# A change to a kernel

A Trainium2 kernel in raw Bass. Each change is traced through the code before it is run; then its result is given, and at the end why.

## The inputs

From the reference program:

~~~python
kernel_name = 'mk_recurrent_d2_jaxref_r8_7bb7ac'
~~~

The reference program's inputs, by name, type and shape:

~~~text
L0_attn_x: float32 [2, 1024, 128]
L0_attn_Wqkv: float32 [128, 384]
L0_attn_bqkv: float32 [384]
L0_attn_Wproj: float32 [128, 128]
L0_attn_bproj: float32 [128]
L0_ffn_norm_gamma: float32 [128]
L0_ffn_slot_norm_gamma: float32 [128]
L0_ffn_slot_embeds: float32 [8, 64, 128]
L0_ffn_w1: float32 [8, 128, 512]
L0_ffn_b1: float32 [8, 512]
L0_ffn_w2: float32 [8, 512, 128]
L0_ffn_b2: float32 [8, 128]
L1_attn_w_qkv: float32 [384, 128]
L1_attn_b_qkv: float32 [384]
L1_attn_w_out: float32 [128, 128]
L1_attn_b_out: float32 [128]
L1_ffn_wg: float32 [128, 16]
L1_ffn_bg: float32 [16]
L1_ffn_w1: float32 [16, 128, 32]
L1_ffn_b1: float32 [16, 32]
L1_ffn_w2: float32 [16, 32, 128]
L1_ffn_b2: float32 [16, 128]
L1_ffn_gamma: float32 [128]
L1_ffn_beta: float32 [128]
~~~

## The kernel

This version passes the check below. Parts that the changes do not touch are left out, as marked.

~~~python
from contextlib import ExitStack
import concourse.bass as bass
import math
import numpy as np
from concourse import mybir
F32 = mybir.dt.float32
BF16 = mybir.dt.bfloat16
I32 = mybir.dt.int32
ALU = mybir.AluOpType
ACT = mybir.ActivationFunctionType
AX = mybir.AxisListType
P = 128
B, T, E = 2, 1024, 128
NT = B * T // P
TB = T // P
H, D = 16, 8
HG = 4
GB = H // HG
NG = B * GB
SCALE = float(D) ** -0.5
TERMS = 9
KR = TERMS * D
KM = KR + 2
MR = 4 * D
VC = D + 1
VP = 32
QUERY_COPIES = ((0, 0, 2), (2, 0, 3))
KEY_COPIES = ((0, 0, 3), (3, 0, 2), (5, 1, 1), (6, 0, 1))
STORES = 16 * (len(QUERY_COPIES) + len(KEY_COPIES))
NEG = -1.0e30
ONES = float(np.array([0x3F803F80], np.uint32).view(np.float32)[0])
FLOOR = -3.0e38
BANK = 512
LN_EPS = 1e-5
# ... lines 35 to 39 left out
CAP = T // 2
QC = 4
QW = T // QC
ROUNDS = 15
ROUTES = 4
LAST = ((1, 2), (1, 3))
BURST_END = (("hid", NE0 - 1), ("hid1", 1, FC1 - 1), ("hid1", 2, FC1 - 1), ("hid1", 3, FC1 - 1))
UNITS, STEP = [], []
for half in range(2):
    first = 4 * half
# ... lines 50 to 54 left out
    UNITS += [[(first, h, q, 512, 0)] for h in range(HG)]
    STEP.append((len(UNITS), 4, half, [first + 1, first + 3], (0, 384)))
    UNITS += [[(first + 1, h, q + 128, 384, 0), (first + 3, h, q + 384, 128, 384)] for h in range(HG)]
    STEP.append((len(UNITS), 2, half, [first + 2], (0, 256)))
    UNITS += [[(first + 2, h, q + 256, 256, 0), (first + 2, h + 1, q + 256, 256, 256)] for h in (0, 2)]
NU = len(UNITS)
RING = NU // 3
NS = len(STEP)
HALF_END = [max(n for n in range(NS) if STEP[n][2] == half) for half in range(2)]
PATTERN = [[(i, 0, 512)] for i in (4, 5, 6, 7)] + [
    [(2, 0, 256), (3, 0, 256)], [(6, 512, 256), (7, 512, 256)],
    [(1, 0, 128), (3, 256, 128), (5, 512, 128), (7, 768, 128)],
    [(i, P * i, 128) for i in range(4)], [(i, P * i, 128) for i in range(4, 8)]]
NM = 2 * len(PATTERN)
def place(step, head, j):
    first, count = STEP[step][0], STEP[step][1]
    for u in range(first, first + count):
        for piece in UNITS[u]:
            if piece[0] == j and piece[1] == head:
                return u, piece
def summed_steps(unit):
    n, u = divmod(unit, NU)
    return n * NS + next(k for k in range(NS) if u < STEP[k][0] + STEP[k][1]) + 1
HOP, TILING, COLUMN, COLUMN4, LAND, FIRST = 0.2, 0.1, 0.000425, 0.0017, 4.0, 3.0
SHAPE, STAY = {"max": "rows", "pv": "columns", "eo": "halves"}, 10.0
WINDOW, KEEP, REGAIN = 3.4133, 0.48, 0.8
WEIGHT = {"max": 0.25, "shift": 0.25}
ENGINES = ("PE", "ACT", "DVE", "POOL", "SP")
LATER = {"lt": "soft", "lg": "comb"}
GELU = ("hid", "hid1")
COST = {
# ... lines 86 to 101 left out
     "left": (0, "", (("POOL", 1.16),)), "low": (0, "", (("POOL", 1.16),)),
    "xr": (0, "", (("ACT", 1.2),)),
    "store": (0, "", (("SP", 4.0),)), "ldmax": (0, "", (("SP", 1.3),)), "ldexp": (0, "", (("SP", 4.0),)),
    "ldw": (0, "", (("SP", 1.3),)), "ldwA": (0, "", (("SP", 2.0),)), "ldwB": (0, "", (("SP", 2.0),)),
    "ldf1": (0, "", (("SP", 8.0),)), "res": (0, "", (("SP", 0.7),)),
}
def cost(what):
    kind, arg = what[0], what[1:]
    if kind == "max":
        masks = 2 * COLUMN * BANK + TILING + 0.1 if arg[1] // 2 >= 7 else 0.0
        return COLUMN * BANK + masks, "D", (("DVE", 1.2),)
    if kind == "exp":
        return COLUMN * BANK, "A", (("ACT", 0.54),)
    if kind == "pv":
        return COLUMN4 * sum(place(arg[1], 0, j)[1][3] for j in STEP[arg[1]][3]), "", ()
    if kind == "mask":
        return 0, "", (("POOL", 0.16 * STEP[arg[1]][1] * len(STEP[arg[1]][4])),)
    if kind == "sum":
        return 0, "", (("POOL", 1.27) if arg[0] else ("DVE", 0.62),)
    if kind == "add":
        return 0, "", (("DVE", 1.0) if arg in LAST else ("POOL", 2.6),)
    if kind == "norm":
        return 0, "", (("POOL", 0.8) if arg[0] else ("DVE", 0.42),)
    if kind == "root":
        return 0, "", (("DVE", 2.4) if what[1:] == (0, 0) else ("POOL", 2.4),)
    return COST[kind]
def needs(what):
    kind, arg = what[0], what[1:]
# ... lines 130 to 142 left out
        before = (L, c - 1) if c else (L - 1, 3)
# ... lines 144 to 150 left out
    if kind in ("left", "middle", "low"):
# ... lines 152 to 225 left out
        return [("lnstat", L)]
    if kind == "ln":
        return [("lnroot", L)]
    if kind == "ldmax":
        return [("store", n // NG, 2 * (n // GB % 2) + 1), ("store", n // NG, 2 * (n // GB % 2))] + (
            [("max", n - 2, NM - 1)] if n >= 2 else [])
    if kind == "ldexp":
        return [("ldmax", n)] + ([("exp", n - 2, NU - 1)] if n >= 2 else [])
    if kind == "max":
        return [("ldmax", n)]
    if kind == "top":
        return [("max", n, NM - 1)] + ([("halve", n - 2)] if n >= 2 else [])
    if kind == "halve":
        return [("top", n)] + ([("shift", n - 1)] if n else [])
    if kind == "shift":
        return [("halve", n)] + ([("exp", n - 2, NU - 1)] if n >= 2 else []) + ([("exp", n - 1, 0)] if n else [])
    if kind == "exp":
        unit = n * NU + u - RING
        return ([("shift", n), ("ldexp", n)] if u == 0 else []) + (
            [("pv",) + divmod(summed_steps(unit) - 1, NS)] if unit >= 0 else [])
    if kind == "mask":
        return [("exp", n, STEP[u][0] + STEP[u][1] - 1)]
    if kind == "pv":
        start = u in (0, HALF_END[0] + 1)
        return [("mask", n, u) if STEP[u][4] else ("exp", n, STEP[u][0] + STEP[u][1] - 1)] + (
            [("v", n // NG, 2 * (n // GB % 2) + k) for k in range(2)] if u == 0 else []) + (
            [("pvout", n, 0) if u else ("pvout", n - 1, 1)] if start and (n or u) else [])
    if kind == "pvout":
# ... lines 254 to 269 left out
def streams():
    made = []
# ... lines 272 to 283 left out
    made.append([w for u in range(B * NB0) for w in (("disp", u, 0), ("disp", u, 1), ("slot", u))])
# ... lines 285 to 291 left out
    made.append([("silu", L, b) for L in range(2) for b in range(B)])
    made += [[("ldwA",)], [("ldwB",)], [("ldf1",)]]
    made.append([("wg", c) for c in range(4)] + [("logit",), ("es",)] + [("routes", n) for n in range(ROUTES)] + [("rT",)] + [
        w for k in range(ROUNDS) for w in (("count", k), ("total", k))] + [("limit",), ("offs",)])
    made.append([("hid1", c, f) for c in range(4) for f in range(FC1)])
    made.append([("z", c, k) for c in range(4) for k in range(4)])
    made += [[("lnstat", c), ("lnroot", c)] + [("ln", c, k) for k in range(4)] for c in range(4)]
    groups = range(2 * NG)
    made += [[("ldmax", n) for n in groups], [("ldexp", n) for n in groups]]
    made.append([w for n in groups for w in [("max", n, u) for u in range(NM)] + [("top", n)]])
    made += [[("halve", n) for n in groups], [("shift", n) for n in groups]]
    made.append([("exp", n, u) for n in groups for u in range(NU)])
    made.append([("mask", n, s) for n in groups for s in range(NS) if STEP[s][4]])
    made.append([("pv", n, s) for n in groups for s in range(NS)])
    made.append([("pvout", n, half) for n in groups for half in range(2)])
    made.append([("out", n, half) for n in groups for half in range(2)])
    made += [[(kind, L, b, half) for L in range(2) for b in range(B)] for half in range(2) for kind in ("rden", "heads")]
    made.append([("attT", L, c) for L in range(2) for c in range(4)])
    made += [[("proj", L, c), ("add", L, c)] for L in range(2) for c in range(4)]
    made.append([("res", c) for c in range(4)])
    return made
def schedule():
# ... lines 314 to 321 left out
    def lasts(what):
        pe, ring, takers = price[what]
        return pe + sum(us + HOP for _, us in takers) + (LAND if takers and takers[0][0] == "SP" or what[0] == "shift" else 0.0)
    def first(what):
        return "PE" if price[what][0] else price[what][2][0][0]
    def behind(what):
        pe, ring, takers = price[what]
        ends = [lasts(what) + tail[w] for w in users.get(what, ())]
        if follows[what]:
            ends.append(max([pe] + [us for _, us in takers]) + tail[follows[what]])
        return max(ends, default=0.0)
# ... lines 333 to 342 left out
    def run(at, us, weight):
        while us > 1e-9:
            k = int(at / WINDOW)
            while len(granted) <= k:
                granted.append(1.0 if worked[-1] >= (KEEP if granted[-1] == 1.0 else REGAIN) else 0.5)
                worked.append(0.0)
            part = min(us / granted[k], (k + 1) * WINDOW - at + 1e-9)
            worked[k] += part * weight / WINDOW
            us -= part * granted[k]
            at += part
        return at
    held = {}
    order, done, last = [], {}, {what: takers[-1][0] if takers else "PE" for what, (_, _, takers) in price.items()}
# ... lines 356 to 389 left out
        at, what, row = placed
        row.pop()
        order.append(what)
        kind = what[0]
# ... lines 394 to 405 left out
        elif kind in LATER.values():
# ... lines 407 to 410 left out
        done[what] = end
        if kind in GELU:
            burst = None if what in BURST_END else kind
    return order
ORDER = schedule()
CELL, UNIT, NTH = {}, {}, {}
for what in ORDER:
    if cost(what)[1] == "A":
        CELL[what] = len(CELL)
# ... lines 420 to 422 left out
    NTH[what] = 1 + sum(w[:same] == what[:same] for w in NTH)
def summed(n, step):
    return n * NS + step + 1
def refine(eng, own, src, guess, work):
    for n in range(3):
        own.link(eng.tensor_tensor(work, guess, guess, ALU.mult))
        own.link(eng.tensor_tensor(work, work, src, ALU.mult))
        own.link(eng.tensor_scalar(work, work, -0.5, 1.5, ALU.mult, ALU.add))
        last = eng.tensor_tensor(guess, guess, work, ALU.mult)
        if n < 2:
            own.link(last)
    return last
def normalise(eng, src, dst, mv, scale, tiles):
    for t in tiles:
        last = eng.tensor_scalar(dst[:, t, :], src[:, t, :], mv[:, t, 0:1], scale[:, t:t + 1], ALU.subtract, ALU.mult)
    return last
class Chain:
    def __init__(self, eng, sem):
        self.eng, self.sem, self.n = eng, sem, 0
    def link(self, ins):
        self.n += 1
        ins.then_inc(self.sem, 1)
        self.eng.wait_ge(self.sem, self.n)
def wait(eng, sem, value):
    if not isinstance(value, int) or value > 0:
        eng.wait_ge(sem, value)
def block_kernel(nc, a, out):
    ctx = ExitStack()
    with ctx:
        def sb(name, shape, dt=F32):
            return ctx.enter_context(nc.sbuf_tensor(name, shape, dt))
        def sem(name):
            return ctx.enter_context(nc.semaphore(name))
        q_dram = [nc.dram_tensor(f"q_thirds{n}", [B, 5, D, H, T], BF16, kind="Internal").ap() for n in range(2)]
        k_dram = [nc.dram_tensor(f"k_thirds{n}", [B, 7, D, H, T], BF16, kind="Internal").ap() for n in range(2)]
# ... lines 458 to 463 left out
        identb = sb("identb", [P, P], BF16)
# ... lines 465 to 483 left out
        qop = sb("qop", [P, 2, HG, T], BF16)
        kop = sb("kop", [P, 2, HG, T], BF16)
        vals = sb("vals", [P, B, TB, H, VC])
        probs = sb("probs", [P, RING, BANK])
        raw = sb("raw", [P, TB, GB, HG, VC])
        att = sb("att", [P, TB, GB * HG, D])
        attT = sb("attT", [P, 2, BANK])
        outT = sb("outT", [P, 2, BANK])
        rden = sb("rden", [P, TB, GB, HG])
        maxes = sb("maxes", [P, HG, TB, 4])
        top = sb("top", [P, 2, HG, TB])
        shift = sb("shift", [P, 2, HG, TB], BF16)
        shiftT = sb("shiftT", [2 * HG * TB, P], BF16)
        gam0 = sb("gam0", [P, 2])
        b1c = sb("b1c", [P, NE0, HC0])
        count = sb("count", [P, 3])
        pick = sb("pick", [P, 4])
        chosen = sb("chosen", [P, 1], I32)
        tried = sb("tried", [P, 3], I32)
        need = sb("need", [P, 1])
        F = sb("F", [P, 9984])
        xr = F[:, 0:2048].rearrange("p (t e) -> p t e", t=NT)
        dispT = F[:, 2048:4096].rearrange("p (r t) -> p r t", r=2)
# ... lines 507 to 524 left out
        before = F[:, 4480:4608]
# ... lines 526 to 537 left out
        ps = ctx.enter_context(nc.psum_tensor("ps", [P, 8, BANK], F32))
        def bank(n):
            return ps[:, n, :]
        def quarter(n, k):
            return ps[:, n, P * k:P * k + P]
        def two_banks(n):
            return ps[:, n:n + 2, :]
# ... lines 545 to 553 left out
        s_cells_full, s_cells_read = sem("cells_full"), sem("cells_read")
        s_root = sem("second_roots")
        s_stat, s_norm, s_xr = sem("row_moments"), sem("normed"), sem("soft_xr")
        s_embstat, s_emb = sem("slot_moments"), sem("soft_emb")
        s_high, s_left, s_middle, s_low = (sem(w) for w in ("high", "less_high", "middle", "low"))
        s_summed = [sem(f"summed{n}") for n in range(2)]
        s_stored = [sem(f"stored{r}") for r in range(2)]
        s_mload = [sem(f"max_operands{r}") for r in range(2)]
        s_xload = [sem(f"exp_operands{r}") for r in range(2)]
        s_shift_in = [sem(f"shift_in{r}") for r in range(2)]
        s_clear, s_rowtop, s_top, s_masked, s_pv = sem("sums_cleared"), sem("row_tops"), sem("shift_ready"), sem("diagonal_masked"), sem("values_summed")
        s_outT, s_rden, s_heads, s_added = sem("sums_copied"), sem("denominators"), sem("heads_normalised"), sem("x_added")
        s_colmax, s_colsum, s_diag, s_rowmax, s_rsum = sem("column_max"), sem("column_sum"), sem("column_scaled"), sem("row_max"), sem("row_scale")
        s_silu, s_closed = sem("gate_ready"), sem("last_x_added")
        s_logit, s_es, s_route, s_count = sem("logits"), sem("logit_exps"), sem("route"), sem("count")
        s_limit, s_taken, s_lnstat, s_ln = sem("limit"), sem("taken"), sem("z_moments"), sem("z_scaled")
        s_dve, s_pool = sem("vector_own"), sem("pool_own")
        s_out = sem("out_stored")
        block = ctx.enter_context(nc.Block())
        @block.sync
        def _(sp):
# ... lines 575 to 584 left out
            for what in ORDER:
                kind, arg = what[0], what[1:]
                if kind == "store":
# ... lines 588 to 590 left out
                    for n, dram, copies in ((0, q_dram[L], QUERY_COPIES), (1, k_dram[L], KEY_COPIES)):
                        sp.wait_ge(s_low, NTH["low", L, c, n])
                        for a0, first, number in copies:
                            sp.dma_start(dram[b, a0:a0 + number, :, :, span].rearrange("a d h t -> (d h) a t"),
                                         third[:, half, n, first:first + number, :]).then_inc(s_stored[half], 16)
                elif kind == "ldmax":
                    n, = arg
# ... lines 598 to 600 left out
                    if n >= 2:
                        sp.wait_ge(s_units_full, UNIT["max", n - 2, NM - 1] + 1)
                    for dst, dram, a0 in ((qmx, q_dram[L], 0), (kmx, k_dram[L], 3)):
                        sp.dma_start(dst[:, n % 2, :], dram[b, a0:a0 + 4, :, heads, :].rearrange("a d h t -> h (a d) t")
                                     ).then_inc(s_mload[n % 2], 16)
                elif kind == "ldexp":
                    n, = arg
                    r, L, b, heads = n % 2, n // NG, n // GB % 2, slice(n % GB * HG, n % GB * HG + HG)
                    if n >= 2:
                        sp.wait_ge(s_cells_full, CELL["exp", n - 2, NU - 1] + 1)
                    else:
                        sp.wait_ge(s_ones, 2)
                    q_rows = q_dram[L][b, 2:5, :, heads, :].rearrange("a d h t -> (a d) (h t)")
                    k_rows = k_dram[L][b, 0:5, :, heads, :].rearrange("a d h t -> (a d) (h t)")
                    for i in range(3):
                        rows_i = slice(3 * D * i, 3 * D * i + 3 * D)
                        sp.dma_start(qop[rows_i, r, :, :].rearrange("p h t -> p (h t)"), q_rows).then_inc(s_xload[r], 16)
                        sp.dma_start(kop[rows_i, r, :, :].rearrange("p h t -> p (h t)"),
                                     k_rows[D * i:D * i + 3 * D, :]).then_inc(s_xload[r], 16)
                elif kind == "shift":
                    n, = arg
                    sp.wait_ge(s_cells_read, CELL[what] + 1)
                    for part in range(2):
                        sp.dma_start(qop[KR + part:KR + part + 1, n % 2, :, :],
                                     shiftT[HG * TB * part:HG * TB * part + HG * TB, :]).then_inc(s_shift_in[n % 2], 16)
                elif kind == "ldw":
                    e, = arg
                    if e < 4:
                        sp.wait_ge(s_cells_full, CELL["slot", B * NB0 - 1] + 1)
                    else:
                        sp.wait_ge(s_units_full, UNIT["eo", (e - 4) // 2] + 1)
                    sp.dma_start(w1s[:, e % 4, :], a["w1_0"][:, e, :]).then_inc(s_we[e % 4], 16)
                    sp.dma_start(w2s[:, e % 4], a["w2_0"][:, e]).then_inc(s_we[e % 4], 16)
                elif kind == "ldwA":
                    last = UNIT["qk", 0, 3, 1]
                    sp.wait_ge(s_units_read[last % 2], last // 2 + 1)
                    for dst, name in ((wqk, "wqk1"), (wv, "wv1"), (bqk, "bqk1")):
                        sp.dma_start(dst[:], a[name]).then_inc(s_wA, 16)
                elif kind == "ldwB":
                    last = UNIT["proj", 0, 3]
                    sp.wait_ge(s_units_read[last % 2], last // 2 + 1)
                    for dst, name in ((wp, "wp1"), (bpb, "bpb1")):
                        sp.dma_start(dst[:], a[name]).then_inc(s_wB, 16)
                elif kind == "ldf1":
                    sp.wait_ge(s_cells_read, CELL["mix", NT - 1] + 1)
                    for dst, name in ((wg, "wg"), (bgb, "bgb"), (rw1, "rw1"), (rw2, "rw2"), (rb1, "rb1"), (rb2, "rb2"),
                                      (gam1, "gam1"), (bet1, "bet1"), (blocksum, "blocksum"), (before, "before"),
                                      (rank, "rank"), (steps, "steps"), (spread, "spread")):
                        sp.dma_start(dst, a[name]).then_inc(s_f1, 16)
                elif kind == "res":
                    c, = arg
# ... lines 652 to 660 left out
        def _(pool):
# ... lines 662 to 665 left out
            pool.wait_ge(s_ones, 1)
            pool.memset(qop[64:P].rearrange("p r h t -> p (r h t)").bitcast(F32), 0.0).then_inc(s_ones, 1)
            pool.wait_ge(s_ones, 2)
            for what in ORDER:
# ... lines 670 to 675 left out
                elif kind == "left":
                    L, c, n = arg
                    pool.wait_ge(s_summed[L], NTH["sum", L, c, n])
                    pool.wait_ge(s_high, NTH["high", L, c, n])
                    pool.tensor_tensor(rope[:, c % 2, n, :], rope[:, c % 2, n, :], third[:, c % 2, n, 0, :],
                                       ALU.subtract).then_inc(s_left, 1)
                elif kind == "low":
                    L, c, n = arg
                    pool.wait_ge(s_left, NTH["left", L, c, n])
                    pool.wait_ge(s_middle, NTH["middle", L, c, n])
                    pool.tensor_tensor(third[:, c % 2, n, 2, :], rope[:, c % 2, n, :], third[:, c % 2, n, 1, :],
                                       ALU.subtract).then_inc(s_low, 1)
                elif what == ("root", 0, 1):
                    for c in range(2, 4):
# ... lines 690 to 704 left out
                elif kind == "mask":
                    n, step = arg
                    first, number = STEP[step][0], STEP[step][1]
                    slot = first % RING
                    pool.wait_ge(s_cells_read, CELL["exp", n, first + number - 1] + 1)
                    for column in STEP[step][4]:
                        where = probs[:, slot:slot + number, column:column + P]
                        last = pool.affine_select(where, where, [[0, number], [1, P]], ALU.is_ge, 0.0, base=0,
                                                  channel_multiplier=-1)
                    last.then_inc(s_masked, 1)
                elif kind == "halve":
                    n, = arg
                    pool.wait_ge(s_rowtop, n + 1)
                    if n:
                        pool.wait_ge(s_cells_full, CELL["shift", n - 1] + 1)
                    own.link(pool.tensor_copy(shift[:, 0], top[:, n % 2]))
                    pool.tensor_tensor(shift[:, 1], top[:, n % 2], shift[:, 0], ALU.subtract).then_inc(s_top, 1)
                elif kind == "heads":
                    L, b, half = arg
                    four = slice(4 * half, 4 * half + 4)
                    pool.wait_ge(s_rden, NTH["rden", L, b, half])
                    if L or b:
                        pool.wait_ge(s_cells_full, CELL[("attT",) + divmod(4 * L + 2 * b + half - 2, 4)] + 1)
                    pool.tensor_tensor(att[:, four].rearrange("p i g c -> p (i g) c"),
                                       raw[:, four, :, :, 0:D].rearrange("p i g h c -> p (i g h) c"),
                                       rden[:, four].rearrange("p i g h -> p (i g h)").unsqueeze(2).to_broadcast(
                                           [P, 4 * GB * HG, D]), ALU.mult).then_inc(s_heads, 1)
                elif kind == "add" and arg not in LAST:
                    L, c = arg
# ... lines 734 to 755 left out
        def _(act):
            for dst, name, done in ((ident, "ident", s_ident), (wqk, "wqk0", s_wA), (wv, "wv0", s_wA), (bqk, "bqk0", s_wA),
                                    (identb, "identb", s_masks), (maskq, "maskq", s_masks),
                                    (wp, "wp0", s_wB), (bpb, "bpb0", s_wB), (bv, "bv", s_bv)):
                act.dma_start(dst[:], a[name]).then_inc(done, 16)
            for what in ORDER:
                kind, arg = what[0], what[1:]
                at = 4 + CELL.get(what, 0) % 3
                pair = 2 * (UNIT.get(what, 0) % 2)
                if kind == "xT":
                    L, c = arg
                    act.wait_ge(s_cells_full, CELL[what] + 1)
                    act.activation(xnT[:, BANK * c:BANK * c + BANK], bank(at), ACT.Copy).then_inc(s_cells_read, 1)
                elif kind == "xr":
                    c, = arg
# ... lines 771 to 780 left out
                elif kind == "v":
# ... lines 782 to 786 left out
                    act.activation(vals[:, c // 2, 4 * (c % 2):4 * (c % 2) + 4, :, 0:D].rearrange("p k h c -> p (k h) c"),
                                   bank(at).rearrange("p (n c) -> p n c", c=D), ACT.Copy).then_inc(s_cells_read, 1)
                elif kind == "embT":
                    act.wait_ge(s_f0, 48)
                    act.wait_ge(s_cells_full, CELL[what] + 1)
                    act.activation(semT, bank(at), ACT.Copy, scale=gam0[:, 1:2]).then_inc(s_cells_read, 1)
                elif kind == "high":
                    L, c, n = arg
# ... lines 795 to 797 left out
                elif kind == "middle":
                    L, c, n = arg
                    act.wait_ge(s_left, NTH["left", L, c, n])
                    act.activation(third[:, c % 2, n, 1, :], rope[:, c % 2, n, :], ACT.Copy).then_inc(s_middle, 1)
                elif kind == "soft":
                    u, = arg
# ... lines 804 to 836 left out
                elif kind == "ct":
                    t, = arg
                    act.wait_ge(s_cells_full, CELL[what] + 1)
                    act.activation(combT[:, t % 4].rearrange("p k c -> p (k c)"), bank(at), ACT.Copy).then_inc(s_cells_read, 1)
                elif kind == "mix":
                    t, = arg
                    act.wait_ge(s_rsum, NTH["rs", t // 4])
                    act.wait_ge(s_cells_full, CELL[what] + 1)
                    act.activation(gate[:, t, :], quarter(at, 0), ACT.Copy, scale=stat[:, 4, t:t + 1]).then_inc(s_cells_read, 1)
                elif kind == "silu":
                    L, b = arg
                    if L:
                        act.wait_ge(s_ln, max(NTH["ln", 2 * b, 3], NTH["ln", 2 * b + 1, 3]))
                    else:
                        act.wait_ge(s_cells_read, CELL["mix", TB * b + TB - 1] + 1)
                    eight = gate[:, TB * b:TB * b + TB, :]
                    act.activation(eight, eight, ACT.Silu).then_inc(s_silu, 1)
# ... lines 854 to 866 left out
                    act.activation(rhid[:, FC1 * (c % 2) + f, :], bank(at), ACT.Gelu, bias=rb1[:, f:f + 1]
                                   ).then_inc(s_cells_read, 1)
                elif kind == "exp":
                    n, u = arg
                    act.wait_ge(s_cells_full, CELL[what] + 1)
                    if n * NU + u >= RING:
                        act.wait_ge(s_pv, summed_steps(n * NU + u - RING))
                    act.activation(probs[:, u % RING, :], bank(at), ACT.Exp, scale=SCALE).then_inc(s_cells_read, 1)
                elif kind == "shift":
                    n, = arg
                    act.wait_ge(s_cells_full, CELL[what] + 1)
                    if n:
                        act.wait_ge(s_shift_in[(n - 1) % 2], 32 * ((n - 1) // 2 + 1))
                    act.activation(shiftT[:, :], bank(at)[0:2 * HG * TB, 0:P // 2].bitcast(BF16), ACT.Copy
                                   ).then_inc(s_cells_read, 1)
                elif kind == "pvout":
                    n, half = arg
                    act.wait_ge(s_pv, summed(n, HALF_END[half]))
                    act.activation(outT[:, half, :], bank(7), ACT.Copy).then_inc(s_outT, 1)
                elif kind == "out":
                    n, half = arg
                    act.wait_ge(s_cells_full, CELL[what] + 1)
                    if n >= GB:
                        act.wait_ge(s_heads, NTH[("heads",) + divmod(n // GB - 1, 2) + (half,)])
                    act.activation(raw[:, 4 * half:4 * half + 4, n % GB, :, :],
                                   bank(at).rearrange("p (i h c) -> p i h c", i=4, h=HG)[:, :, :, 0:VC], ACT.Copy
                                   ).then_inc(s_cells_read, 1)
        @block.vector
        def _(dve):
            own = Chain(dve, s_dve)
            def moments(src, stats, dst, tiles):
                for t in tiles:
                    last = dve.bn_stats(stats[:, t, :], src[:, t, :])
                own.link(last)
                for t in tiles:
                    last = dve.bn_aggr(dst[:, t, :], stats[:, t, :])
                own.link(last)
            def guess(dst, src):
                own.link(dve.tensor_scalar(dst.bitcast(I32), src.bitcast(I32), 1, None, ALU.logical_shift_right))
                return dve.tensor_scalar(dst.bitcast(I32), dst.bitcast(I32), -1, 0x5F3759DF, ALU.mult, ALU.add)
            def routes(part):
                logit, soft, low, pick1, pick2, tmp = sc
                wide = [P, NT, NE1]
# ... lines 910 to 912 left out
                def first_best(pick, left):
                    own.link(dve.tensor_reduce(row, left, AX.X, ALU.max))
                    own.link(dve.tensor_tensor(tmp, left, spread_row, ALU.is_equal))
                    own.link(dve.tensor_tensor(tmp, tmp, ranks, ALU.mult))
                    own.link(dve.tensor_reduce(row, tmp, AX.X, ALU.max))
                    own.link(dve.tensor_tensor(pick, tmp, spread_row, ALU.is_equal))
# ... lines 919 to 941 left out
            for what in ORDER:
# ... lines 943 to 1046 left out
                elif kind == "logit":
# ... lines 1048 to 1051 left out
                    own.link(dve.tensor_reduce(row, sc[0], AX.X, ALU.max))
                    dve.tensor_tensor(sc[0], sc[0], row.unsqueeze(2).to_broadcast([P, NT, NE1]), ALU.subtract).then_inc(s_logit, 1)
                elif kind == "routes":
                    if arg[0] == 0:
# ... lines 1056 to 1106 left out
                        dve.wait_ge(s_units_read[made % 2], made // 2 + 1)
                    moments(gate, bnst, mv, range(4 * c, 4 * c + 4))
                    own.link(dve.tensor_scalar(root[:, 0, 0, four], mv[:, four, 1], LN_EPS, None, ALU.add))
                    guess(root[:, 0, 1, four], root[:, 0, 0, four]).then_inc(s_lnstat, 1)
                elif kind == "max":
                    heads, pattern = 2 * (arg[1] % 2), arg[1] // 2
                    dve.wait_ge(s_units_full, unit + 1)
                    both = two_banks(pair)
                    if arg[1] == 0 and arg[0]:
                        dve.wait_ge(s_rowtop, arg[0])
                    dst = maxes[:, heads:heads + 2]
                    if pattern < 4:
                        src, dst = both, dst[:, :, 4 + pattern, 0]
                    elif pattern < 6:
                        i = 2 + 4 * (pattern - 4)
                        src, dst = both.rearrange("p h (n c) -> p h n c", n=2), dst[:, :, i:i + 2, 1]
                    else:
                        src = both.rearrange("p h (n c) -> p h n c", n=4)
                        dst = dst[:, :, 1:TB:2, 2] if pattern == 6 else dst[:, :, 4 * (pattern - 7):4 * (pattern - 7) + 4, 3]
                    dve.tensor_reduce(dst, src, AX.X, ALU.max).then_inc(s_units_read[pair // 2], 1)
                elif kind == "top":
                    n, = arg
                    for u in (NM - 2, NM - 1):
                        last = UNIT["max", n, u]
                        dve.wait_ge(s_units_read[last % 2], last // 2 + 1)
                    if n >= 2:
                        dve.wait_ge(s_top, n - 1)
                    dve.tensor_reduce(top[:, n % 2], maxes[:, :, :, :], AX.X, ALU.max, negate=True).then_inc(s_rowtop, 1)
        @block.tensor
        def _(pe):
            def mm(out_, lhsT, rhs, first=True, last=True):
                return pe.matmul(out_, lhsT, rhs, start=first, stop=last)
            for what in ORDER:
                kind, arg = what[0], what[1:]
                cell, unit = CELL.get(what, 0), UNIT.get(what, 0)
                at, pair = 4 + cell % 3, 2 * (unit % 2)
                if what in CELL:
# ... lines 1144 to 1161 left out
                elif kind == "qk":
                    L, c, n = arg
                    pe.wait_ge(s_cells_read, CELL["xT", L, c] + 1)
                    pe.wait_ge(s_wA, 48 * (L + 1))
                    mm(bank(pair), wqk[:, n, :], xnT[:, BANK * c:BANK * c + BANK]).then_inc(s_units_full, 1)
                elif kind == "xrT":
                    c, = arg
# ... lines 1169 to 1238 left out
                elif kind == "attT":
                    L, c = arg
                    pe.wait_ge(s_heads, NTH["heads", L, c // 2, c % 2])
                    for k in range(4):
                        i = 4 * (c % 2) + k
# ... lines 1244 to 1270 left out
                elif kind == "offs":
                    pe.wait_ge(s_limit, 1)
                    mm(bank(pair)[:, 0:1], blocksum, count[:, 0:1], True, False)
                    mm(bank(pair)[:, 0:1], before, count[:, 1:2], False, True).then_inc(s_units_full, 1)
                elif kind == "hid1":
                    c, f = arg
# ... lines 1277 to 1282 left out
                elif kind == "z":
                    c, k = arg
                    pe.wait_ge(s_cells_read, CELL["hid1", c, FC1 - 1] + 1)
                    b, i = divmod(4 * c + k, TB)
                    for f in range(FC1):
                        mm(quarter(pair, 0), rhid[:, FC1 * (c % 2) + f, P * k:P * k + P], rw2[:, f, :], f == 0, False)
                    q, half = divmod(i, 2)
                    mm(quarter(pair, 0), taken[:, P * half:P * half + P], rb2[:, q, b, :], False, True).then_inc(s_units_full, 1)
                elif kind == "max":
                    n, u = arg
                    r, heads, pieces, diagonal = n % 2, (2 * (u % 2), 2 * (u % 2) + 1), PATTERN[u // 2], u // 2 >= 7
                    pe.wait_ge(s_mload[r], 32 * (n // 2 + 1))
                    pe.wait_ge(s_masks, 32)
                    if diagonal:
                        for k in range(2):
                            mm(bank(pair + k).rearrange("p (n c) -> p n c", n=4), identb[:, :],
                               maskq[:, :].unsqueeze(1).to_broadcast([P, 4, P]), True, False)
                    c = 0
                    for i, k0, w in pieces:
                        for k, h in enumerate(heads):
                            rows_h = slice(MR * h, MR * h + MR)
                            last = mm(bank(pair + k)[:, c:c + w], qmx[rows_h, r, P * i:P * i + P],
                                      kmx[rows_h, r, k0:k0 + w], not diagonal, not diagonal or c + w == BANK)
                        c += w
                    last.then_inc(s_units_full, 1)
                elif kind == "exp":
                    n, u = arg
                    r = n % 2
                    if u == 0:
                        pe.wait_ge(s_xload[r], 96 * (n // 2 + 1))
                        pe.wait_ge(s_shift_in[r], 32 * (n // 2 + 1))
                    for j, h, q, w, c in UNITS[u]:
                        last = mm(bank(at)[:, c:c + w], kop[:, r, h, P * j:P * j + P], qop[:, r, h, q:q + w])
                    last.then_inc(s_cells_full, 1)
                elif kind == "shift":
                    pe.wait_ge(s_top, arg[0] + 1)
                    pe.transpose(bank(at)[0:2 * HG * TB, 0:P // 2].bitcast(BF16),
                                 shift[:, :, :, :].rearrange("p a h i -> p (a h i)"), identb[:, :]).then_inc(s_cells_full, 1)
                elif kind == "pv":
                    n, step = arg
                    first, number, half, keys, diagonal = STEP[step]
                    if step == 0:
                        pe.wait_ge(s_clear, 1)
                        pe.wait_ge(s_cells_read, CELL["v", n // NG, 2 * (n // GB % 2) + 1] + 1)
                    if step in (0, HALF_END[0] + 1):
                        wait(pe, s_outT, 2 * n + half)
                    pe.wait_ge(s_cells_read, CELL["exp", n, first + number - 1] + 1)
                    if diagonal:
                        pe.wait_ge(s_masked, NTH["mask", n, step])
# ... lines 1332 to 1406 left out
def kernel(**inputs):
# ... lines 1408 to 1413 left out
    a = {k[3:]: nc.dram_tensor(k, v.shape, mybir.dt.from_np(v.dtype), kind="ExternalInput").ap()
         for k, v in arrays.items()}
    out = nc.dram_tensor("out", (B, T, E), F32, kind="ExternalOutput").ap()
# ... lines 1417 to 1420 left out
~~~

## The check

Each version is built for the chip and then run in the instruction-level simulator with its race detector on. The run must end, and the outputs must be finite and agree with the reference within bounds. A version can fail by a data race, a semaphore race, a deadlock, NaN or inf, wrong values, a read of memory that it has not written, or a refusal by the build. The simulator fills memory that was never written with NaN and refuses most reads of bytes that still belong to an earlier tile. The race detector takes semaphore waits and drains, with what follows from them, as order. Queue order serves between TensorE's matmuls and transposes, except in the row-tile case below; on another engine it does not order a compute instruction's write after an earlier compute instruction's read, whatever the distance. It also counts as data races, when nothing orders them, two engines on one PSUM bank and 32-partition quadrant, reads included; two matmuls from different row tiles of one tiling mode into one bank and quadrant; and two Pool instructions in which different Q7 cores both read or both write the same 16 partitions, the cores being counted from each operand's start partition. A wait on an engine's compute instruction covers its earlier compute instructions. Most reads of SBUF or PSUM bytes last written under another tensor's name are refused, padding included.

## Change 1, to the kernel above

~~~diff
--- before.py
+++ after.py
@@ -61,11 +61,17 @@
 RING = NU // 3
 NS = len(STEP)
 HALF_END = [max(n for n in range(NS) if STEP[n][2] == half) for half in range(2)]
-PATTERN = [[(i, 0, 512)] for i in (4, 5, 6, 7)] + [
-    [(2, 0, 256), (3, 0, 256)], [(6, 512, 256), (7, 512, 256)],
-    [(1, 0, 128), (3, 256, 128), (5, 512, 128), (7, 768, 128)],
-    [(i, P * i, 128) for i in range(4)], [(i, P * i, 128) for i in range(4, 8)]]
-NM = 2 * len(PATTERN)
+PATTERN = [[(2, 0, 256), (3, 0, 256)], [(1, 0, 128), (3, 256, 128), (5, 512, 128), (7, 768, 128)],
+           [(i, P * i, 128) for i in range(4)]] + [[(i, 0, 512)] for i in (4, 5, 6, 7)] + [
+    [(6, 512, 256), (7, 512, 256)], [(i, P * i, 128) for i in range(4, 8)]]
+NM, DIAGONAL = 2 * len(PATTERN), (2, 8)
+SPLIT = (0, 8)
+UNITS_DONE = {0: 6, 1: NM, 2: NM}
+FIRST_UNIT = [0, STEP[HALF_END[0] + 1][0]]
+def parts(n):
+    return (0, 1) if n in SPLIT else (2,)
+def of_part(kind, n, part):
+    return [(kind, n, other) for other in parts(n) if part == other or 2 in (part, other)]
 def place(step, head, j):
     first, count = STEP[step][0], STEP[step][1]
     for u in range(first, first + count):
@@ -108,7 +114,7 @@
 def cost(what):
     kind, arg = what[0], what[1:]
     if kind == "max":
-        masks = 2 * COLUMN * BANK + TILING + 0.1 if arg[1] // 2 >= 7 else 0.0
+        masks = 2 * COLUMN * BANK + TILING + 0.1 if arg[1] // 2 in DIAGONAL else 0.0
         return COLUMN * BANK + masks, "D", (("DVE", 1.2),)
     if kind == "exp":
         return COLUMN * BANK, "A", (("ACT", 0.54),)
@@ -232,16 +238,18 @@
     if kind == "ldexp":
         return [("ldmax", n)] + ([("exp", n - 2, NU - 1)] if n >= 2 else [])
     if kind == "max":
-        return [("ldmax", n)]
+        return [("ldmax", n)] + ([("top", n - 1, parts(n - 1)[-1])] if n and u == 0 else [])
     if kind == "top":
-        return [("max", n, NM - 1)] + ([("halve", n - 2)] if n >= 2 else [])
+        return [("max", n, UNITS_DONE[c] - 1)] + (of_part("halve", n - 2, c) if n >= 2 else [])
     if kind == "halve":
-        return [("top", n)] + ([("shift", n - 1)] if n else [])
+        return [("top", n, c)] + (of_part("shift", n - 1, c) if n else [])
     if kind == "shift":
-        return [("halve", n)] + ([("exp", n - 2, NU - 1)] if n >= 2 else []) + ([("exp", n - 1, 0)] if n else [])
+        return [("halve", n, c)] + ([("exp", n - 2, NU - 1)] if n >= 2 else []) + (
+            [("exp", n - 1, FIRST_UNIT[1])] if n else [])
     if kind == "exp":
         unit = n * NU + u - RING
-        return ([("shift", n), ("ldexp", n)] if u == 0 else []) + (
+        return ([("ldexp", n)] if u == 0 else []) + (
+            of_part("shift", n, FIRST_UNIT.index(u)) if u in FIRST_UNIT else []) + (
             [("pv",) + divmod(summed_steps(unit) - 1, NS)] if unit >= 0 else [])
     if kind == "mask":
         return [("exp", n, STEP[u][0] + STEP[u][1] - 1)]
@@ -298,8 +306,8 @@
     made += [[("lnstat", c), ("lnroot", c)] + [("ln", c, k) for k in range(4)] for c in range(4)]
     groups = range(2 * NG)
     made += [[("ldmax", n) for n in groups], [("ldexp", n) for n in groups]]
-    made.append([w for n in groups for w in [("max", n, u) for u in range(NM)] + [("top", n)]])
-    made += [[("halve", n) for n in groups], [("shift", n) for n in groups]]
+    made.append([("max", n, u) for n in groups for u in range(NM)])
+    made += [[(kind, n, part) for n in groups for part in parts(n)] for kind in ("top", "halve", "shift")]
     made.append([("exp", n, u) for n in groups for u in range(NU)])
     made.append([("mask", n, s) for n in groups for s in range(NS) if STEP[s][4]])
     made.append([("pv", n, s) for n in groups for s in range(NS)])
@@ -492,8 +500,9 @@
         rden = sb("rden", [P, TB, GB, HG])
         maxes = sb("maxes", [P, HG, TB, 4])
         top = sb("top", [P, 2, HG, TB])
-        shift = sb("shift", [P, 2, HG, TB], BF16)
+        shift = sb("shift", [P, 2 * HG * TB], BF16)
         shiftT = sb("shiftT", [2 * HG * TB, P], BF16)
+        shiftH = sb("shiftH", [2 * HG, 2, BANK], BF16)
         gam0 = sb("gam0", [P, 2])
         b1c = sb("b1c", [P, NE0, HC0])
         count = sb("count", [P, 3])
@@ -560,7 +569,7 @@
         s_stored = [sem(f"stored{r}") for r in range(2)]
         s_mload = [sem(f"max_operands{r}") for r in range(2)]
         s_xload = [sem(f"exp_operands{r}") for r in range(2)]
-        s_shift_in = [sem(f"shift_in{r}") for r in range(2)]
+        s_shift_in = [[sem(f"shift_in{half}{r}") for r in range(2)] for half in range(2)]
         s_clear, s_rowtop, s_top, s_masked, s_pv = sem("sums_cleared"), sem("row_tops"), sem("shift_ready"), sem("diagonal_masked"), sem("values_summed")
         s_outT, s_rden, s_heads, s_added = sem("sums_copied"), sem("denominators"), sem("heads_normalised"), sem("x_added")
         s_colmax, s_colsum, s_diag, s_rowmax, s_rsum = sem("column_max"), sem("column_sum"), sem("column_scaled"), sem("row_max"), sem("row_scale")
@@ -618,11 +627,15 @@
                         sp.dma_start(kop[rows_i, r, :, :].rearrange("p h t -> p (h t)"),
                                      k_rows[D * i:D * i + 3 * D, :]).then_inc(s_xload[r], 16)
                 elif kind == "shift":
-                    n, = arg
+                    n, part = arg
                     sp.wait_ge(s_cells_read, CELL[what] + 1)
-                    for part in range(2):
-                        sp.dma_start(qop[KR + part:KR + part + 1, n % 2, :, :],
-                                     shiftT[HG * TB * part:HG * TB * part + HG * TB, :]).then_inc(s_shift_in[n % 2], 16)
+                    if part == 2:
+                        for k in range(2):
+                            sp.dma_start(qop[KR + k:KR + k + 1, n % 2, :, :], shiftT[HG * TB * k:HG * TB * k + HG * TB, :]
+                                         ).then_inc(s_shift_in[k][n % 2], 16)
+                    else:
+                        sp.dma_start(qop[KR:KR + 2, n % 2, :, BANK * part:BANK * part + BANK], shiftH[:, part, :]
+                                     ).then_inc(s_shift_in[part][n % 2], 16)
                 elif kind == "ldw":
                     e, = arg
                     if e < 4:
@@ -713,12 +726,20 @@
                                                   channel_multiplier=-1)
                     last.then_inc(s_masked, 1)
                 elif kind == "halve":
-                    n, = arg
-                    pool.wait_ge(s_rowtop, n + 1)
+                    n, part = arg
+                    pool.wait_ge(s_rowtop, NTH["top", n, part])
                     if n:
-                        pool.wait_ge(s_cells_full, CELL["shift", n - 1] + 1)
-                    own.link(pool.tensor_copy(shift[:, 0], top[:, n % 2]))
-                    pool.tensor_tensor(shift[:, 1], top[:, n % 2], shift[:, 0], ALU.subtract).then_inc(s_top, 1)
+                        pool.wait_ge(s_cells_full, max(CELL[w] for w in of_part("shift", n - 1, part)) + 1)
+                    if part == 2:
+                        src = top[:, n % 2]
+                        high, low = (shift[:, HG * TB * k:HG * TB * k + HG * TB].rearrange("p (h i) -> p h i", h=HG) for k in range(2))
+                    else:
+                        src = top[:, n % 2, :, 4 * part:4 * part + 4]
+                        both = shift[:, HG * TB * part:HG * TB * part + HG * TB].rearrange("p (i a h) -> p a h i", i=4, a=2)
+                        high, low = both[:, 0], both[:, 1]
+                    own.link(pool.tensor_copy(high, src))
+                    last = pool.tensor_tensor(low, src, high, ALU.subtract)
+                    last.then_inc(s_top, 1)
                 elif kind == "heads":
                     L, b, half = arg
                     four = slice(4 * half, 4 * half + 4)
@@ -873,12 +894,17 @@
                         act.wait_ge(s_pv, summed_steps(n * NU + u - RING))
                     act.activation(probs[:, u % RING, :], bank(at), ACT.Exp, scale=SCALE).then_inc(s_cells_read, 1)
                 elif kind == "shift":
-                    n, = arg
+                    n, part = arg
                     act.wait_ge(s_cells_full, CELL[what] + 1)
                     if n:
-                        act.wait_ge(s_shift_in[(n - 1) % 2], 32 * ((n - 1) // 2 + 1))
-                    act.activation(shiftT[:, :], bank(at)[0:2 * HG * TB, 0:P // 2].bitcast(BF16), ACT.Copy
-                                   ).then_inc(s_cells_read, 1)
+                        for half in range(2):
+                            act.wait_ge(s_shift_in[half][(n - 1) % 2], 16 * ((n - 1) // 2 + 1))
+                    if part == 2:
+                        act.activation(shiftT[:, :], bank(at)[0:2 * HG * TB, 0:P // 2].bitcast(BF16), ACT.Copy
+                                       ).then_inc(s_cells_read, 1)
+                    else:
+                        act.activation(shiftH[:, part, :], bank(at)[0:2 * HG, 0:BANK // 2].bitcast(BF16), ACT.Copy
+                                       ).then_inc(s_cells_read, 1)
                 elif kind == "pvout":
                     n, half = arg
                     act.wait_ge(s_pv, summed(n, HALF_END[half]))
@@ -1113,25 +1139,29 @@
                     dve.wait_ge(s_units_full, unit + 1)
                     both = two_banks(pair)
                     if arg[1] == 0 and arg[0]:
-                        dve.wait_ge(s_rowtop, arg[0])
+                        dve.wait_ge(s_rowtop, NTH["top", arg[0] - 1, parts(arg[0] - 1)[-1]])
                     dst = maxes[:, heads:heads + 2]
-                    if pattern < 4:
-                        src, dst = both, dst[:, :, 4 + pattern, 0]
-                    elif pattern < 6:
-                        i = 2 + 4 * (pattern - 4)
+                    if pattern in (0, 7):
+                        i = 2 if pattern == 0 else 6
                         src, dst = both.rearrange("p h (n c) -> p h n c", n=2), dst[:, :, i:i + 2, 1]
+                    elif pattern == 1 or pattern in DIAGONAL:
+                        i = 4 * DIAGONAL.index(pattern) if pattern != 1 else 0
+                        src = both.rearrange("p h (n c) -> p h n c", n=4)
+                        dst = dst[:, :, 1:TB:2, 2] if pattern == 1 else dst[:, :, i:i + 4, 3]
                     else:
-                        src = both.rearrange("p h (n c) -> p h n c", n=4)
-                        dst = dst[:, :, 1:TB:2, 2] if pattern == 6 else dst[:, :, 4 * (pattern - 7):4 * (pattern - 7) + 4, 3]
+                        src, dst = both, dst[:, :, 1 + pattern, 0]
                     dve.tensor_reduce(dst, src, AX.X, ALU.max).then_inc(s_units_read[pair // 2], 1)
                 elif kind == "top":
-                    n, = arg
-                    for u in (NM - 2, NM - 1):
+                    n, part = arg
+                    done = UNITS_DONE[part]
+                    for u in (done - 2, done - 1):
                         last = UNIT["max", n, u]
                         dve.wait_ge(s_units_read[last % 2], last // 2 + 1)
                     if n >= 2:
-                        dve.wait_ge(s_top, n - 1)
-                    dve.tensor_reduce(top[:, n % 2], maxes[:, :, :, :], AX.X, ALU.max, negate=True).then_inc(s_rowtop, 1)
+                        dve.wait_ge(s_top, max(NTH[w] for w in of_part("halve", n - 2, part)))
+                    some = slice(0, TB) if part == 2 else slice(4 * part, 4 * part + 4)
+                    dve.tensor_reduce(top[:, n % 2, :, some], maxes[:, :, some, :], AX.X, ALU.max, negate=True
+                                      ).then_inc(s_rowtop, 1)
         @block.tensor
         def _(pe):
             def mm(out_, lhsT, rhs, first=True, last=True):
@@ -1290,7 +1320,7 @@
                     mm(quarter(pair, 0), taken[:, P * half:P * half + P], rb2[:, q, b, :], False, True).then_inc(s_units_full, 1)
                 elif kind == "max":
                     n, u = arg
-                    r, heads, pieces, diagonal = n % 2, (2 * (u % 2), 2 * (u % 2) + 1), PATTERN[u // 2], u // 2 >= 7
+                    r, heads, pieces, diagonal = n % 2, (2 * (u % 2), 2 * (u % 2) + 1), PATTERN[u // 2], u // 2 in DIAGONAL
                     pe.wait_ge(s_mload[r], 32 * (n // 2 + 1))
                     pe.wait_ge(s_masks, 32)
                     if diagonal:
@@ -1310,14 +1340,23 @@
                     r = n % 2
                     if u == 0:
                         pe.wait_ge(s_xload[r], 96 * (n // 2 + 1))
-                        pe.wait_ge(s_shift_in[r], 32 * (n // 2 + 1))
+                    if u in FIRST_UNIT and (n in SPLIT or u == 0):
+                        for half in (FIRST_UNIT.index(u),) if n in SPLIT else (0, 1):
+                            pe.wait_ge(s_shift_in[half][r], 16 * (n // 2 + 1))
                     for j, h, q, w, c in UNITS[u]:
                         last = mm(bank(at)[:, c:c + w], kop[:, r, h, P * j:P * j + P], qop[:, r, h, q:q + w])
                     last.then_inc(s_cells_full, 1)
                 elif kind == "shift":
-                    pe.wait_ge(s_top, arg[0] + 1)
-                    pe.transpose(bank(at)[0:2 * HG * TB, 0:P // 2].bitcast(BF16),
-                                 shift[:, :, :, :].rearrange("p a h i -> p (a h i)"), identb[:, :]).then_inc(s_cells_full, 1)
+                    n, part = arg
+                    pe.wait_ge(s_top, NTH["halve", n, part])
+                    if part == 2:
+                        last = pe.transpose(bank(at)[0:2 * HG * TB, 0:P // 2].bitcast(BF16), shift[:, :], identb[:, :])
+                    else:
+                        for i in range(4):
+                            first = 2 * HG * (4 * part + i)
+                            last = pe.transpose(bank(at)[0:2 * HG, i * P // 2:(i + 1) * P // 2].bitcast(BF16),
+                                                shift[:, first:first + 2 * HG], identb[:, :])
+                    last.then_inc(s_cells_full, 1)
                 elif kind == "pv":
                     n, step = arg
                     first, number, half, keys, diagonal = STEP[step]
~~~

### Trace

1. The diff, hunk by hunk.
 - Tables: `PATTERN` is reordered; `DIAGONAL`, `SPLIT`, `UNITS_DONE`, `FIRST_UNIT`, `parts` and `of_part` are new.
 - `cost`: the diagonal test becomes membership in `DIAGONAL`.
 - `needs`: edges of max, top, halve, shift and exp.
 - `streams`: top leaves the max stream; top, halve and shift carry a part.
 - Buffers: `shift` is flat [128, 64] bf16; `shiftH` [8, 2, 512] bf16 is new.
 - Semaphores: `s_shift_in` becomes two by two.
 - SP shift, Pool halve, ACT shift, DVE max and top, PE max, exp and shift follow.

2. Do the reordered patterns still land in the right `maxes` cells? New pattern 0 covers i=2,3 over keys 0:256. The DVE takes `pattern in (0, 7)` with i=2, slot 1. Pattern 1 covers i=1,3,5,7 and writes `1:TB:2`, slot 2. Pattern 2 is diagonal, with `DIAGONAL.index(2)`=0, so i 0:4 in slot 3. Patterns 3..6 are i=4..7 and `1 + pattern` gives 4..7, slot 0. Pattern 7 has i=6, slot 1. Pattern 8 gives i=4, slot 3. The set of written cells equals the old one, so cells never written by a pattern are also the same set. PE uses `u // 2 in DIAGONAL`, so the mask matmul with start true still precedes the accumulating pieces only in patterns 2 and 8.

3. Does top part 0 have its data after 6 units? It reads `maxes[:, :, 0:4, :]`. For i=3 that needs keys 0:256 (pattern 0), 256:384 (pattern 1) and the diagonal block (pattern 2). Units 0..5 are exactly patterns 0..2 for both head pairs. DVE waits on the reads of units 4 and 5, and a wait on a compute instruction covers the engine's earlier compute instructions. Units 6..17 write i≥4 only, disjoint from part 0's read. Part 1 waits for units 16 and 17. Both regions are supplied.

4. Could group n+1 overwrite `maxes` before top n reads it? Unit 0 waits `NTH["top", n-1, parts(n-1)[-1]]`. With tops in stream order, top(0,0)=1, top(0,1)=2, top(1,2)=3, ..., top(7,2)=9, top(8,0)=10, top(8,1)=11. Max(1,0) therefore waits for 2 and max(9,0) for 11. The new `needs` edge puts that top earlier in ORDER, so DVE does not wait on its own future.

5. `top[:, n % 2]` is written by top n and read by halve n. Top(2,2) waits for the maximum over halves (0,0) and (0,1), that is 2. Top(8,0) waits for halve(6,2). Top(10,2) waits for both halves of 8. The edges of `needs` match. Halve(n, part) waits for `NTH["top", n, part]`, and `s_rowtop` gains one per top. The line that sets `same` in `NTH` is left out; the printed uses with single semaphores (mask, heads, left) all count over the whole kind.

6. Pool halve layout. For part 0, `shift[:, 0:32]` viewed as (i=4, a=2, h=4) makes column 8i+4a+h; `both[:, 0]` is [P, h, i] and the source `top[:, n%2, :, 0:4]` is [P, 4, 4]. The shapes agree. Part 1 uses columns 32:64. For part 2, `high` is columns 0:32 as (h i) and `low` 32:64, which equals the old (a h i) flattening. The subtract reads `high`, and `own.link` waits between. All operands are in SBUF and start at partition 0, so no Q7 core crosses.

7. Can halve overwrite `shift` while PE reads it? Halve(1,2) waits for `max(CELL)` of shift(0,0) and shift(0,1). Halve(8,0) and halve(8,1) wait for shift(7,2). Halve(9,2) waits for both shifts of 8. Within group 0, halve(0,1) writes columns 32:64 while shift(0,0) reads `first`=0,8,16,24, each 8 wide. Nothing overlaps, and the old low write is ordered through `s_top`, PE and `s_cells_full`.

8. Are the four transposes legal and correct? Each takes [128, 8] bf16 and writes [8, 128] bf16 at fp32 columns 64i to 64i+64, total 256 of 512. They share a bank, but the Trainium skill's PSUM page says transposes overwrite and that several packed in one bank are fine, since only bits are cleared and nothing accumulates. The counts are even and the starts 4-byte aligned. The increment sits on the last one, and PE matmuls complete in program order. ACT reads `[0:8, 0:256].bitcast(BF16)` = [8, 512] into `shiftH[:, part, :]`, all of it written.

9. Does the DMA map correctly? Source partition 4a+h, column 128i+p. The destination `qop[72:74, r, :, 512*part:+512]` is [2, 4, 512], walked as a, h, t. Element order matches with t = 512·part+128i+p. Each side takes partitions from dim 0. The unsplit form already mixes [32, 128] with [1, 4, 1024], so unequal shapes with equal counts can be accepted. The part 2 sources are unchanged.

10. Semaphore counts for `s_shift_in[half][r]`. Unsplit: k=0 and k=1 each add 16. Split: part 0 adds 16 to half 0, part 1 to half 1. So each group adds 16 per semaphore. n=0 reaches 16, n=2 32, n=8 80; the wait `16 * (n // 2 + 1)` gives 16, 32, 80. Can two increments be in flight on one semaphore? DMA n=2 follows ACT's shift 2, and ACT at n=1 waited both halves of group 0. One outstanding DMA per semaphore holds.

11. `shiftH` and `shiftT` reuse. Shift(0,1) writes slot 1 of `shiftH` while the slot 0 DMA reads, which is disjoint. Shift(8,0) overwrites slot 0, whose reader was waited for at n=1. Shift(9,2) overwrites `shiftT`, last read by n=7, waited for at n=8 as 16·4=64 on r=1. Each byte read was written under the same name.

12. Does exp read `qop` columns whose shift has not landed? `HALF_END[0]` is 2, so `FIRST_UNIT` is [0, 10] (4+4+2 units). The definition of `q` is left out; the printed query spans q..q+512 with `first = 4 * half` show half-sized ranges. In split groups u=0 waits for half 0 and u=10 for half 1; unsplit u=0 waits for both. The part 1 DMA writes columns 512:1024 while the first half is computed, apart from the columns it reads, on the consistent reading of `q`.

13. Do those DMAs race with group n-2's readers? `needs` keeps `("exp", n-2, NU-1)` for every part, so shift's cell is later, and SP's `s_cells_read` wait covers ACT reads that followed those matmuls. For n=0 the Pool memset of rows 64:128 precedes halve through Pool's own `s_ones` wait at 2.

14. Is there a cycle? shift(n,0) needs exp(n-1,10), which needs shift(n-1,1) and earlier items; exp(n,0) needs only part 0. ACT's wait for both halves of n-1 concerns DMAs placed earlier in the shift stream. All printed waits point backwards in ORDER. `c` in `needs` is bound in left-out lines, as is most of `schedule`; the printed `before = (L, c - 1)` shows it as the second argument for that use.

15. Space grows by 2 KiB per partition and two semaphores; the total cannot be formed from printed lines. Local names `half`, `first`, `both`, `last` are rebound only within branches that set them before use.

16. No fault is met. The riskiest access is the part 1 DMA into `qop[72:74, r, :, 512:1024]` beside first-half exp matmuls; disjoint columns and `pe.wait_ge(s_shift_in[half][r], 16 * (n // 2 + 1))` at u=10 close it. The remaining risk is in left-out lines and space. The forecast is that the version should pass.

Verdict before the run: it passes the check (chance of passing: 86 in 100).

### Result

The version passed the check. It also gave the right result on a Trainium2 chip.

## Why change 1 passed

A near version deadlocked:

~~~text
DeadlockException: Deadlock detected!
simulate(): machine quiescent with 14 timeline(s) still parked — deadlock:
  Core 0: DVE waits for an instruction of its own.
  Core 0: DVE is stuck at I-3979 (TensorReduce, kernel.py:1153): row_tops (Sem147) is 1 and must be >= 2. DVE I-3982 (TensorReduce, kernel.py:1163) would add 1, but comes 2 instructions after this wait, on the same engine; 16 more instructions would add to it.
  Core 0: PL is stuck at I-545 (TensorCopy, kernel.py:740): row_tops (Sem147) is 1 and must be >= 2. DVE I-3982 (TensorReduc
~~~

From that version to this one:

~~~diff
--- before.py
+++ after.py
@@ -239,5 +239,5 @@
         return [("ldmax", n)] + ([("exp", n - 2, NU - 1)] if n >= 2 else [])
     if kind == "max":
-        return [("ldmax", n)]
+        return [("ldmax", n)] + ([("top", n - 1, parts(n - 1)[-1])] if n and u == 0 else [])
     if kind == "top":
         return [("max", n, UNITS_DONE[c] - 1)] + (of_part("halve", n - 2, c) if n >= 2 else [])
~~~

The place most likely to break is the order of `top` and `max` on DVE. The old stream put `("top", n)` after all of group n's `max` units. The change gives the tops a stream of their own, so that order no longer comes for free. `max` of group n, unit 0 still waits on DVE for `NTH["top", arg[0] - 1, parts(arg[0] - 1)[-1]]`, which DVE itself increments.

The new edge `[("top", n - 1, parts(n - 1)[-1])] if n and u == 0` makes `schedule` place that top first.

The near version lacks only this edge. Its DVE is stuck at a TensorReduce with `row_tops` at 1 and 2 needed, while DVE I-3982, which would add 1, comes later on the same engine. The value 2 fits `("top", 0, 1)`, so the stuck instruction is very likely `("max", 1, 0)`. Pool waits for the same value, likely in `("halve", 0, 1)`.

The deciding rule comes from the code and the message: an engine that waits in its own program order for its own later increment never gets past the wait. Once ordered, the wait keeps group 1 from overwriting `maxes` before the last top of group 0 has read it.

The trace in hindsight. Step 4 decided it: it tied the wait of unit 0 to the new `needs` edge and said that DVE "does not wait on its own future". Its counts 2, 9, 10 and 11 recount correctly.

Step 14 is false in "which needs shift(n-1,1)". A `shift(n,0)` with a predecessor exists only at n=8, and group 7 is unsplit, so the item is `shift(7,2)`; no cycle follows.

Step 16 named the `qop` DMA as the riskiest access, though the near run failed at the order of step 4.

Steps 5, 12, 14 and 15 rested partly on left-out lines: the `NTH` definition, the step table behind `HALF_END[0]` and 10, the scheduler with the binding of `c`, and the space total. The pass settles these doubts for this build.

To carry over. When a change moves items out of a shared stream that fixed their order, check every wait on an increment by the same engine: the scheduler needs an explicit edge that places the incrementing item before that wait.
